# A change to a kernel

A Trainium2 kernel in raw Bass. Each change is traced through the code before it is run; then its result is given, and at the end why.

## The inputs

From the reference program:

~~~python
kernel_name = 'mk_gnn_resnorm_d4_gnn_r32_586bf6'
~~~

The reference program's inputs, by name, type and shape:

~~~text
x: float32 [3125, 128]
src: int32 [53125]
dst: int32 [53125]
edge_attr_128: float32 [53125, 128]
L0_gnn_eps1: float32 []
L0_gnn_w1a: float32 [128, 128]
L0_gnn_b1a: float32 [128]
L0_gnn_g1: float32 [128]
L0_gnn_bt1: float32 [128]
L0_gnn_w1b: float32 [128, 128]
L0_gnn_b1b: float32 [128]
L0_gnn_eps2: float32 []
L0_gnn_w2a: float32 [128, 128]
L0_gnn_b2a: float32 [128]
L0_gnn_g2: float32 [128]
L0_gnn_bt2: float32 [128]
L0_gnn_w2b: float32 [128, 128]
L0_gnn_b2b: float32 [128]
L1_gnn_msg_W1: float32 [384, 128]
L1_gnn_msg_b1: float32 [128]
L1_gnn_msg_W2: float32 [128, 128]
L1_gnn_msg_b2: float32 [128]
L1_gnn_upd_W1: float32 [256, 128]
L1_gnn_upd_b1: float32 [128]
L1_gnn_upd_W2: float32 [128, 128]
L1_gnn_upd_b2: float32 [128]
L1_gnn_ln_gamma: float32 [128]
L1_gnn_ln_beta: float32 [128]
L2_gnn_W1: float32 [3, 256, 256]
L2_gnn_b1: float32 [3, 256]
L2_gnn_gamma: float32 [3, 256]
L2_gnn_beta: float32 [3, 256]
L2_gnn_W2: float32 [3, 128, 256]
L2_gnn_b2: float32 [3, 128]
L3_gnn_W1: float32 [128, 128]
L3_gnn_b1: float32 [128]
L3_gnn_W2: float32 [128, 128]
L3_gnn_b2: float32 [128]
~~~

## The kernel

This version passes the check below. Parts that the changes do not touch are left out, as marked.

~~~python
from contextlib import ExitStack
import numpy as np
import concourse.bass as bass
from concourse import mybir
F32 = mybir.dt.float32
I32 = mybir.dt.int32
BF16 = mybir.dt.bfloat16
FP16 = mybir.dt.float16
FP8 = mybir.dt.float8e4
I8 = mybir.dt.int8
ALU = mybir.AluOpType
ACT = mybir.ActivationFunctionType
AX = mybir.AxisListType
D = 128
N_NODES = 3125
N_TILES = -(-N_NODES // D)
NP = N_TILES * D
# ... lines 18 to 21 left out
EP = NG * GE
WIN = 64
N_WIN = NP // WIN
# ... lines 25 to 28 left out
ADJ_WIN = 20
# ... lines 30 to 33 left out
SPILLS = 5
# ... lines 35 to 38 left out
N_LAYERS2 = 3
WIDE_FROM = WIN
HALVES = (slice(0, N_TILES // 2), slice(N_TILES // 2, N_TILES))
FIRST_ENDS = (512, 1024, 1536, 2048, 2432, 2752, NP)
NODES_PER_GROUP = N_NODES * GE / N_EDGES
FIRST_FROM = [-(-b // NODES_PER_GROUP) + 2 for b in FIRST_ENDS[:-1]] + [NG]
FIRST_FROM = [int(g) for g in FIRST_FROM]
FIRST_SPANS = list(zip((0,) + FIRST_ENDS[:-1], FIRST_ENDS))
N_FIRST = len(FIRST_ENDS)
def first_steps():
    last = N_FIRST - 1
    beside = [[] for _ in range(NG)]
    for b in range(last):
        steps = [(b, p, t) for p in (0, 1, 2, None) for t in range(N_TILES)]
        begin, end = FIRST_FROM[b] + 1, min(FIRST_FROM[b + 1] + 1, NG)
        for n, step in enumerate(steps):
# ... lines 55 to 69 left out
ONE_BY_ONE = ["consts", "loaded_sp", "loaded_gam", "loaded_act", "setup_to_pe", "setup_to_dve", "lane_set", "loaded_idx", "windows_set",
              "irregular_set", "act_done", "dve_done", "cleared",
              "e_relu", "idx_lo", "idx_hi", "idx_all", "oh_off", "oh_sq", "msg", "tabd_cast", "tabd_rest", "oh", "oh_x", "mm_x", "add_x", "pre_x", "adj_zero", "key_oh", "lane_sq", "lane_oh",
              "lane_mm", "deg_sum", "deg_mm", "deg_out", "adj_spill",
# ... lines 74 to 80 stand in the diff
         "pre_in": UNROLL, "pre_out": UNROLL, "adj_back": SPILLS}
class Turn:
    def __init__(self, bank, mm, free, out):
        self.bank, self.mm, self.free, self.out = bank, mm, free, out
# ... lines 85 to 91 left out
    def add(self, **counts):
        for name, k in counts.items():
            self.n[name] = self[name] + k
# ... lines 95 to 97 left out
    def turns(self, emptied_by):
        out = []
        for e in emptied_by:
            k = self.turn % 4
            self.turn += 1
            name = {"a": "turn_act", "d": "turn_dve"}[e]
            self.add(turn_mm=1, **{name: 1})
            out.append(Turn(k, self["turn_mm"], self.emptied[k], (name, self[name])))
            self.emptied[k] = out[-1].out
        return out
# ... lines 108 to 110 left out
        self.add(oh=NG, sc_mm=NG, sc_add=NG, oh_x=NG * (N_WIN - 1), mm_x=NG * (N_WIN - 1), add_x=NG * (N_WIN - 1))
    def windows(self):
        self.add(win_out=NG + 1, win_t=NG + 1, sc_add=LAG)
# ... lines 114 to 116 left out
        self.sem, self.n = sem, 0
    def did(self, ins):
        ins.then_inc(self.sem, 1)
        self.n += 1
        return self.n
def build(nc, x_n, x_t, e_t, src_g, idx_g, dst_p, dst_row, src_p, weights, cols, rows, eps, gammas, out):
    with ExitStack() as ctx:
        def sb(name, shape, dt=F32):
            return ctx.enter_context(nc.sbuf_tensor(name, shape, dt))
# ... lines 126 to 131 left out
        ident = sb("ident", [D, D])
        ident_h = sb("ident_h", [D, D], BF16)
        ones = sb("ones", [D, D])
        ones_h = sb("ones_h", [D, 1], FP16)
        eps_c = sb("eps_c", [D, 1])
        node_no = sb("node_no", [D, D])
        win_off = sb("win_off", [D, N_WIN])
        node_col_i = sb("node_col_i", [D, 1], I32)
        dst_rel = sb("dst_rel", [D, NG * GC])
        w0_i = sb("w0_i", [1, LAG + NG], I32)
# ... lines 142 to 147 stand in the diff
        deg, gam_row = deg_all[0:1, :], deg_all[:, 0:N_LAYERS2 * 2 * D]
        tA = sb("tA", [D, NP])
        tN = sb("tN", [D, N_TILES, 2 * D])
        part2 = sb("part2", [D, N_TILES, D], BF16)
        vec = sb("vec", [D, 4 * N_TILES])
# ... lines 153 to 166 left out
        def ring(shape, dt=F32, parts=D):
            at, n = used[0], int(np.prod(shape))
# ... lines 169 to 177 left out
        xT = ring([NP])
# ... lines 179 to 192 left out
        psum = ctx.enter_context(nc.psum_tensor("psum", [D, 8, 512], F32))
        banks, acc_ps, st_ps, x_ps = psum[:, 0:4, :], psum[:, 4:6, :], psum[:, 6, :], psum[:, 7, :]
# ... lines 195 to 224 left out
        S = {name: ctx.enter_context(nc.semaphore(name)) for name in names}
        def W(name):
            at, width = WEIGHTS[name]
            return w_all[:, at:at + width]
        def col(name):
            i = COLS.index(name)
            return col_all[:, i:i + 1]
        def row(name):
            i = ROWS.index(name)
            return row_all[:, i * D:(i + 1) * D]
        def blocks():
            return [(a, min(a + 512, NP)) for a in range(0, NP, 512)]
        def quads():
            return [(t0, min(4, N_TILES - t0)) for t0 in range(0, N_TILES, 4)]
# ... lines 239 to 241 left out
        N_BLOCKS = len(blocks())
        ALTERNATE = "adadada"
# ... lines 244 to 248 left out
        a0, a1 = acc[:, 0, :], acc[:, 1, :]
# ... lines 250 to 252 left out
        y3 = tN[:, :, 0:D]
# ... lines 254 to 257 left out
        sums1 = [(a0, D)]
        sums2 = [(a0, D), (a1, D)]
        node_sums = chan[:, 22:22 + N_BLOCKS]
        msg_col = chan[:, 30:31]
        chan_of = [chan[:, 2 * k:2 * k + 2] for k in range(10)]
# ... lines 263 to 270 stand in the diff
        def edge_ps(j):
            return banks[:, 2 * (j % 2):2 * (j % 2) + 2, :].rearrange("p b f -> p (b f)")
# ... lines 273 to 275 left out
        def count_again(T, first=False):
# ... lines 277 to 280 left out
            T.add(part_cast=6, part_rest=4, again_done=1, again_ready=1, sc_mm=NG, sc_add=NG, oh=NG, cleared=1, oh_x=NG * (N_WIN - 1), mm_x=NG * (N_WIN - 1),
                  add_x=NG * (N_WIN - 1), table_again=16)
            T.ring("slot_in", 16 * TRIPS)
            T.ring("rows_again", 16 * GC * TRIPS)
# ... lines 285 to 290 stand in the diff
            T.ring("slot_in", 64 * UNROLL // E_SLOTS * TRIPS)
            T.ring("rows_in", 16 * GC * TRIPS)
# ... lines 293 to 307 left out
        def idx_at(j, k):
            at = j % (UNROLL // 2) * GC
# ... lines 310 to 329 left out
        def sp_load_e(sp, T, g, j, of=None):
# ... lines 331 to 334 left out
        def e_value(T, i, j, loads=1):
# ... lines 336 to 352 left out
        def dve_wide(dve, T, wide, g, sums):
            with dve.If(wide > 0):
                with dve.Fori(1, N_WIN) as k:
                    at = g * (N_WIN - 1) + k
# ... lines 357 to 382 left out
        def pe_window(pe, T, g, j, halves):
            pe.wait_ge(S["oh"], T["oh"] + g + 1)
            pe.wait_ge(S["win_out"], T["win_out"] + g)
            for c in range(GC):
                at = (c % 2) * WIN
# ... lines 388 to 402 left out
        def dve_window(dve, T, a, w0, slot, halves):
            dve.wait_ge(S["win_t"], T["win_t"] + a - (LAG - 2))
            dve.wait_ge(S["sc_add"], T["sc_add"] + a)
            to = acc[:, 0:halves, bass.ds(w0, WIN)]
            dve.tensor_tensor(to, to, window_ps(slot)[:, 0:halves * WIN].rearrange("p (h n) -> p h n", h=halves), ALU.add
                              ).then_inc(S["sc_add"], 1)
        def dense_out(eng, T):
            for b, (lo, hi) in enumerate(blocks()):
                if b % 2 == 0 and eng is nc.scalar:
                    eng.wait_ge(S["block_mm"], T["block_mm"] + b + 1)
                    eng.activation(a0[:, lo:hi], psum[:, b, 0:hi - lo], ACT.Identity, scale=BYTES_PER_ONE).then_inc(S["block_a"], 1)
                if b % 2 == 1 and eng is nc.vector:
                    eng.wait_ge(S["block_mm"], T["block_mm"] + b + 1)
                    eng.tensor_scalar(a0[:, lo:hi], psum[:, b, 0:hi - lo], BYTES_PER_ONE, None, ALU.mult).then_inc(S["block_d"], 1)
        BLOCK_HALVES = (slice(0, 512 * (N_BLOCKS // 2)), slice(512 * (N_BLOCKS // 2), NP))
        def pe_product(pe, turns, terms, halves_of=None):
            for n_, (k, (a, b)) in enumerate(zip(turns, blocks())):
                if k.free:
                    pe.wait_ge(S[k.free[0]], k.free[1])
                if halves_of and n_ in (0, N_BLOCKS // 2):
                    pe.wait_ge(S[halves_of[0]], halves_of[1] + (2 if n_ else 1))
                for n, (lhs, rhs) in enumerate(terms):
                    mm = pe.matmul(banks[:, k.bank, 0:b - a], lhs, rhs[:, a:b], start=(n == 0), stop=(n == len(terms) - 1))
                mm.then_inc(S["turn_mm"], 1)
        def act_product(act, turns, to, func, bias, sums=None):
            for n, (k, (a, b)) in enumerate(zip(turns, blocks())):
                act.wait_ge(S["turn_mm"], k.mm)
                if sums is None:
                    act.activation(to[:, a:b], banks[:, k.bank, 0:b - a], func, bias=bias).then_inc(S["turn_act"], 1)
                else:
                    end = min(b, N_NODES)
                    if end < b:
# ... lines 435 to 446 stand in the diff
        def act_empty(act, turns, to, spans):
            for k, (t0, n) in zip(turns, spans):
                if k.out[0] == "turn_act":
                    act.wait_ge(S["turn_mm"], k.mm)
                    act.copy(*to(k.bank, t0, n)).then_inc(S["turn_act"], 1)
        def dve_empty(dve, turns, to, spans):
            for k, (t0, n) in zip(turns, spans):
                if k.out[0] == "turn_dve":
                    dve.wait_ge(S["turn_mm"], k.mm)
# ... lines 456 to 461 stand in the diff
            def pair(bank, t0, n):
                return tN[:, t0:t0 + n, at:at + width], banks[:, bank, 0:n * width].rearrange("p (t f) -> p t f", f=width)
            return pair
        def wait_turns(eng, turns):
            for name in ("turn_act", "turn_dve"):
# ... lines 467 to 476 stand in the diff
                mm.then_inc(S["turn_mm"], 1)
        def sp_table(sp, turns, table, width, at=0):
            stored = 0
            for n_, (t0, n) in enumerate(table_quads(width)):
                if t0 + n - stored >= 8 or t0 + n == N_TILES:
                    wait_turns(sp, turns[max(0, n_ - 1):n_ + 1])
                    sp.dma_start(table[stored * D:(t0 + n) * D, :].rearrange("(t p) f -> p t f", p=D),
                                 tN[:, stored:t0 + n, at:at + width]).then_inc(S["table_w"], 16)
                    stored = t0 + n
        def pe_program(pe):
# ... lines 487 to 501 left out
            def first_step(b, p, t):
# ... lines 503 to 510 left out
                else:
                    if t == 0:
                        pe.wait_ge(S["part_cast"], 2 * p + 2)
# ... lines 514 to 519 left out
            for g in range(NG):
# ... lines 521 to 530 left out
                for n, (b, p, t) in enumerate(BESIDE[g]):
                    if n == 0 or (p, t) == (0, 0):
                        pe.wait_ge(S["adj_add"], T["adj_add"] + 2 * FIRST_FROM[b])
                    first_step(b, p, t)
# ... lines 535 to 550 stand in the diff
                pe.wait_ge(S["cleared"], T["cleared"] + 1)
                if with_degrees:
                    pe.matmul(st_ps[:, 0:N_TILES], v_row[:, :], ones[0:1, 0:N_TILES], start=True, stop=False,
# ... lines 554 to 572 left out
            pe.matmul(x_ps[:, 0:1], ones[:, :], small[:, 14:15], start=True, stop=True).then_inc(S["bad_mm"], 1)
# ... lines 574 to 601 left out
                count_again(T)
            def gin(wa, wb, fold=False):
# ... lines 604 to 613 stand in the diff
            def turn_tA():
                product = T["turn_act"]
                pe_turn_tiles(pe, T.turns(ALTERNATE), lambda t: tA[:, t * D:(t + 1) * D], product)
            def turn_xN():
                pe.wait_ge(S["xn_ready"], T["xn_ready"] + 1)
                T.add(xn_ready=1)
                pe_turn_tiles(pe, T.turns(ALTERNATE), lambda t: xN[:, t, :])
            pe.wait_ge(S["again_done"], T["again_done"])
            pe.wait_ge(S["loaded_act"], 16 * 8)
            gin("w1a", "w1b")
            turn_tA()
            again(degrees=True)
            gin("w2a", "w2b", True)
            turn_tA()
            turn_xN()
            pe.wait_ge(S["xt_ready"], 1)
# ... lines 630 to 663 left out
            pe_turn_window(pe, T, NG, (NG + 1) % 2, 1)
            count_block1(T)
# ... lines 666 to 675 stand in the diff
                pe.wait_ge(S["pre"], T["pre"] + g - 1)
                for c in range(GC):
                    mm = pe.matmul(banks[:, 2 * (j % 2) + c // 2, (c % 2) * 256:(c % 2) * 256 + 256],
                                   e_ring[:, j % E_SLOTS, c * D:(c + 1) * D], W(f"ee{l}"), start=True, stop=True)
                mm.then_inc(S["ve_mm"], 1)
# ... lines 681 to 688 stand in the diff
                    mm = pe.matmul(st_ps[0:1, 0:2 * D], outdeg[:, t:t + 1], tN[:, t, :], start=(t == 0), stop=False)
                mm.then_inc(S["st_mm"], 1)
# ... lines 691 to 697 left out
                pe.matmul(st_ps[0:1, 0:2 * D], e_total[:, :], W(f"ee{l}"), start=False, stop=True).then_inc(S["st_mm"], 1)
# ... lines 699 to 707 left out
                pe.matmul(x_ps[:, 0:2 * D], ones[:, :], low_diag, start=True, stop=True).then_inc(S["spread_mm"], 1)
                pe.wait_ge(S["shift_ready"], T["shift_ready"] + 1)
                pe.matmul(x_ps[0:1, 2 * D:3 * D], SH[:, 0:1], W(f"eo_lo{l}"), start=True, stop=False)
                pe.matmul(x_ps[0:1, 2 * D:3 * D], SH[:, 1:2], W(f"eo_hi{l}"), start=False, stop=True).then_inc(S["vrow_mm"], 1)
# ... lines 712 to 721 left out
                pe_turn_window(pe, T, NG, (NG + 1) % 2, 2)
                count_sum2(T)
# ... lines 724 to 733 stand in the diff
                pe_product(pe, T.turns("a" * N_BLOCKS), [(W(w), a0)])
                turn_tA()
        def dve_program(dve):
            T = Tally()
            v = Steps(S["dve_done"])
            dve.wait_ge(S["consts"], 8)
            v.did(dve.tensor_copy(node_no[:, :], scratch[:, 512:640].bitcast(I32)))
# ... lines 741 to 746 stand in the diff
            dve.wait_ge(S["loaded_idx"], 16 * 2)
            dve.wait_ge(v.sem, v.did(dve.tensor_copy(dst_rel[:, :], dst_i)))
            big, neg = scratch[:, 0:NG * GC], scratch[:, 2560:2560 + NG * GC]
            dve.wait_ge(v.sem, v.did(dve.tensor_scalar(neg, dst_rel[:, :], 0.0, 4.0 * NP, ALU.is_lt, ALU.mult)))
# ... lines 751 to 759 left out
            dve.wait_ge(v.sem, v.did(dve.tensor_reduce(ends[:, 0:2], x_ps[0:NG, 0:2 * D].rearrange("p (k f) -> p k f", k=2), AX.X, ALU.min)))
            dve.wait_ge(v.sem, v.did(dve.tensor_reduce(ends[:, 2:4], x_ps[0:NG, 2 * D:4 * D].rearrange("p (k f) -> p k f", k=2), AX.X, ALU.max)))
            v.did(dve.tensor_tensor(small[0:NG, 1:2], ends[:, 0:1], ends[:, 1:2], ALU.min))
            v.did(dve.tensor_tensor(small[0:NG, 2:3], ends[:, 2:3], ends[:, 3:4], ALU.max))
            dve.wait_ge(v.sem, v.did(dve.tensor_tensor(small[0:NG, 24:26], ends[:, 2:4], ends[:, 0:2], ALU.subtract)))
            dve.wait_ge(v.sem, v.did(dve.tensor_tensor(small[0:NG, 3:4], small[0:NG, 2:3], small[0:NG, 1:2], ALU.subtract)))
            v.did(dve.tensor_scalar(small[0:NG, 24:26], small[0:NG, 24:26], float(ADJ_WIN), None, ALU.is_ge))
            dve.wait_ge(v.sem, v.did(dve.tensor_scalar(small[0:NG, 4:5], small[0:NG, 3:4], float(WIDE_FROM), None, ALU.is_ge)))
            line, early = small[0:NG, 27:28], small[0:NG, 30:31]
            dve.wait_ge(v.sem, v.did(dve.tensor_scalar(line, line, NODES_PER_GROUP, -2 * NODES_PER_GROUP, ALU.mult, ALU.add)))
            dve.wait_ge(v.sem, v.did(dve.tensor_scalar(early, small[0:NG, 1:2], line, 0.5, ALU.subtract, ALU.is_lt)))
# ... lines 771 to 814 left out
            def add_counts(g, j):
                for k in range(2):
                    start = dve.value_load(adj_at_i[0:1, bass.ds(2 * g + k, 1)], min_val=0, max_val=N_NODES - 1)
                    to = counts[:, :, bass.ds(start, ADJ_WIN)]
# ... lines 819 to 866 left out
            last.then_inc(S["signed"], 1)
            gather_again = dve.value_load(irregular[0:1, 0:1], min_val=0, max_val=4 * NG + 1)
            def sources(i, j):
                g = i * UNROLL + j
                at = lane_sq[:, 0, :]
# ... lines 872 to 879 left out
                dve.tensor_copy(at[:, 2 * GC:4 * GC], at[:, 0:2 * GC].bitcast(I32)).then_inc(S["src_step"], 1)
                dve.wait_ge(S["src_step"], 2 * g + 2)
                dve.tensor_tensor(lane_ring[:, 0, :, :], node_no[:, :].unsqueeze(1).to_broadcast([D, GC, D]),
                                  at[:, 2 * GC:3 * GC].unsqueeze(2).to_broadcast([D, GC, D]), ALU.is_equal)
                dve.tensor_tensor(lane_ring[:, 1, :, 0:N_TILES], node_no[:, 0:N_TILES].unsqueeze(1).to_broadcast([D, GC, N_TILES]),
                                  at[:, 3 * GC:4 * GC].unsqueeze(2).to_broadcast([D, GC, N_TILES]), ALU.is_equal
                                  ).then_inc(S["src_oh"], 1)
            def gathered(sums, with_sources=False):
                if with_sources:
                    dve.memset(v_row[:, :], 0.0)
                for array, m in sums:
                    v_ = dve.memset(array[0:m, :], 0.0)
                v_.then_inc(S["cleared"], 1)
                dve.wait_ge(S["cleared"], T["cleared"] + 1)
                dve.wait_ge(S["adj_spill"], 16 * SPILLS)
                if T["again_done"] > 1:
                    for k in range(SPILLS):
# ... lines 897 to 908 left out
            def not_gathered():
                for n, (name, k) in enumerate([("sc_mm", NG), ("sc_add", NG), ("oh", NG), ("cleared", 1)]
                                              + [(f"slot_in{j}", 16 * TRIPS) for j in range(UNROLL)]):
                    dve.memset(small[:, 32 + n:33 + n], 0.0).then_inc(S[name], k)
# ... lines 913 to 948 left out
            def turn_tA():
                turns = T.turns(ALTERNATE)
                dve_empty(dve, turns, to_nodes, quads())
                wait_turns(dve, turns)
            def again(src3, sources=False):
# ... lines 954 to 959 left out
                with dve.Else():
                    if sources:
                        for t in range(N_TILES):
                            dve.wait_ge(S["outdeg_set"], t)
                            dve.tensor_scalar(tN[:, :, D:2 * D], counts[:, t, :].rearrange("p (a b) -> p a b", b=D), 1.0, 0.0,
                                              ALU.mult, ALU.add, accum_out=outdeg[:, t:t + 1]).then_inc(S["outdeg_set"], 1)
                    not_gathered()
                    summed()
                dve.memset(small[:, 28:29], 0.0).then_inc(S["again_done"], 1)
                count_again(T)
            def norm(v3, tmp3):
                mean, var, std, inv = (vec[:, k * N_TILES:(k + 1) * N_TILES] for k in range(4))
                dve.wait_ge(v.sem, v.did(dve.tensor_reduce(mean, v3, AX.X, ALU.add)))
                dve.wait_ge(v.sem, v.did(dve.tensor_scalar(mean, mean, 1.0 / D, None, ALU.mult)))
                for h in HALVES:
                    dve.tensor_tensor(v3[:, h, :], v3[:, h, :], mean[:, h].unsqueeze(2).to_broadcast(
                        [D, h.stop - h.start, D]), ALU.subtract).then_inc(S["nrm_cent"], 1)
                for n, h in enumerate(HALVES):
                    dve.wait_ge(S["nrm_sq"], T["nrm_sq"] + n + 1)
                    last = dve.tensor_reduce(var[:, h], tmp3[:, h, :], AX.X, ALU.add)
                last.then_inc(S["nrm_var"], 1)
                dve.wait_ge(S["nrm_std"], T["nrm_std"] + 1)
                dve.wait_ge(v.sem, v.did(dve.reciprocal(inv, std)))
# ... lines 983 to 988 stand in the diff
                T.add(xn_ready=1)
            def turn_xN():
                turns = T.turns(ALTERNATE)
                dve.wait_ge(S["adj_spill"], 16 * SPILLS)
                dve_empty(dve, turns, to_xT, quads())
                wait_turns(dve, turns)
                dve.memset(xT[:, N_NODES:NP], 0.0).then_inc(S["xt_ready"], 1)
            dve.wait_ge(S["loaded_act"], 16 * 8)
            gin(0, tA, "g1", "bt1")
            turn_tA()
            again(y3, True)
            gin(1, tA, "g2", "bt2")
# ... lines 1001 to 1006 stand in the diff
            dve_empty(dve, T.turns(ALTERNATE), to_table(D), quads())
            for k, (t0, n) in zip(T.turns("d" * N_BLOCKS), quads()):
                dve.wait_ge(S["turn_mm"], k.mm)
                o, s = to_table(D, D)(k.bank, t0, n)
                dve.tensor_tensor(o, s, row("msg_b1").unsqueeze(1).to_broadcast([D, n, D]), ALU.add
                                  ).then_inc(S["turn_dve"], 1)
            dve.wait_ge(S["turn_act"], T["turn_act"])
            dve.wait_ge(S["turn_dve"], T["turn_dve"])
# ... lines 1015 to 1018 left out
            dve.memset(small[:, 0:1], 0.0).then_inc(S["pass_ready"], 1)
            def one_hot_T(i, j):
# ... lines 1021 to 1026 left out
                for k in range(2):
# ... lines 1028 to 1034 left out
                    dve.tensor_tensor(rest, of, part, ALU.subtract).then_inc(S["tabd_rest"], 1)
            def add1(i, j):
# ... lines 1037 to 1046 left out
                dve.tensor_tensor(a, a, banks[:, 2 * (j % 2), :].rearrange("p (c f) -> p c f", f=D),
                                  ALU.add).then_inc(S["pre"], 1)
                w0 = dve_window_start(dve, g - LAG)
# ... lines 1050 to 1055 stand in the diff
                for j in range(UNROLL):
                    one_hot_T(i, j + 1)
# ... lines 1058 to 1060 left out
                    one_hot_T(TRIPS - 1, j + 1)
                add1(TRIPS - 1, j)
# ... lines 1063 to 1077 stand in the diff
                dve_empty(dve, T.turns("adadadadadada"), to_table(2 * D), table_quads(2 * D))
                dve.wait_ge(S["turn_act"], T["turn_act"])
                dve.wait_ge(v.sem, v.n)
                dve.memset(small[:, 0:1], 0.0).then_inc(S["pass_ready"], 1)
                v.did(dve.memset(acc[:, 0, GC * 2 * D:NP], 0.0))
                v.did(dve.memset(acc[:, 1, :], 0.0))
                dve.wait_ge(v.sem, v.did(dve.tensor_scalar(SG, gam, 0.0, 2.0, ALU.is_ge, ALU.mult)))
                dve.wait_ge(v.sem, v.did(dve.tensor_scalar(SG, SG, -1.0, None, ALU.add)))
                v.did(dve.tensor_tensor(B1, SG, b1, ALU.mult))
                dve.wait_ge(v.sem, v.did(dve.tensor_tensor(AB, SG, gam, ALU.mult)))
                dve.wait_ge(v.sem, v.did(dve.tensor_scalar(AB, AB, TINY, None, ALU.max)))
                dve.wait_ge(v.sem, v.did(dve.reciprocal(PER, AB)))
                dve.wait_ge(v.sem, v.did(dve.tensor_tensor(PER, PER, bet, ALU.mult)))
                dve.wait_ge(v.sem, v.did(dve.tensor_scalar(PER, PER, -1.0, None, ALU.mult)))
# ... lines 1092 to 1154 left out
                dve.memset(small[:, 0:1], 0.0).then_inc(S["out_w_ready"], 1)
                for a in range(NG, NG + LAG):
                    dve_window(dve, T, a, dve_window_start(dve, a - LAG), (a + LAG) % 2, 2)
                count_sum2(T)
# ... lines 1159 to 1167 stand in the diff
                turn_tA()
            add_and_norm()
        def act_program(act):
# ... lines 1171 to 1174 left out
            for to, of in ins:
                act.dma_start(to, of).then_inc(S["loaded_act"], 16)
            act.wait_ge(S["loaded_sp"], 16 * 3)
            for h in HALVES:
                act.copy(parts[0][:, h, :], xN[:, h, :]).then_inc(S["part_cast"], 1)
            act.wait_ge(S["consts"], 8)
            act.wait_ge(S["lane_set"], 1)
            def lane_trips(lo, hi):
                with act.Fori(lo, hi) as i:
                    for j in range(UNROLL):
# ... lines 1185 to 1187 left out
                        for c in range(GC):
                            sq = act.activation(lane_sq[:, 0, c * D:(c + 1) * D], node_no[:, :], ACT.Square,
                                                bias=lane[:, bass.ds(g * GC + c, 1)])
# ... lines 1191 to 1225 left out
            def gin(ba, bb, func):
                c = chan
                act_product(act, T.turns("a" * N_BLOCKS), a1, ACT.Identity, col(ba), node_sums)
                act.wait_ge(S["turn_act"], T["turn_act"])
# ... lines 1230 to 1236 left out
                for h in BLOCK_HALVES:
                    act.activation(a0[:, h], a1[:, h], ACT.Relu, bias=c[:, 6:7], scale=c[:, 5:6]).then_inc(S["gin_hid"], 1)
# ... lines 1239 to 1244 stand in the diff
                wait_turns(act, turns)
            def turn_xN():
                act.wait_ge(S["adj_spill"], 16 * SPILLS)
                act_empty(act, T.turns(ALTERNATE), to_xT, quads())
            def again(src3, degrees=False):
                for h in HALVES:
                    act.copy(parts[0][:, h, :], src3[:, h, :]).then_inc(S["part_cast"], 1)
# ... lines 1252 to 1254 left out
                act.wait_ge(S["part_cast"], T["part_cast"] + 6)
# ... lines 1256 to 1263 left out
            def norm(v3, tmp3):
                mean, var, std, inv = (vec[:, k * N_TILES:(k + 1) * N_TILES] for k in range(4))
                for n, h in enumerate(HALVES):
                    act.wait_ge(S["nrm_cent"], T["nrm_cent"] + n + 1)
                    act.activation(tmp3[:, h, :], v3[:, h, :], ACT.Square).then_inc(S["nrm_sq"], 1)
                act.wait_ge(S["nrm_var"], T["nrm_var"] + 1)
                act.activation(std, var, ACT.Sqrt, bias=eps_c[:, 0:1], scale=1.0 / D).then_inc(S["nrm_std"], 1)
                count_norm(T)
# ... lines 1272 to 1315 left out
                    cast_tabd(TRIPS - 1, j + 1)
                silu1(TRIPS - 1, j, False)
# ... lines 1318 to 1328 stand in the diff
                act_empty(act, T.turns("adadadadadada"), to_table(2 * D), table_quads(2 * D))
                act.wait_ge(S["pass_ready"], T["pass_ready"] + 1)
# ... lines 1331 to 1336 left out
                def keep(i, j, store):
# ... lines 1338 to 1347 left out
                    act.activation(sq_ps, p, ACT.Square).then_inc(S["sq"], 1)
# ... lines 1349 to 1353 left out
                for j in range(UNROLL):
                    if j + 1 < UNROLL:
                        relu_e(TRIPS - 1, j + 1)
                    if j + 2 == UNROLL:
                        act.wait_ge(S["e_relu"], T["e_relu"] + NG)
                        act.activation(e_sums[:, :], e_sums[:, :], ACT.Identity, accum_out=e_total[:, :]).then_inc(S["e_total"], 1)
# ... lines 1360 to 1363 left out
                act.copy(sums_row[:, 0:2 * D], st_ps[0:1, 0:2 * D]).then_inc(S["stat_in"], 1)
                act.wait_ge(S["stat_var"], T["stat_var"] + 1)
                act.activation(CS, VAR, ACT.Sqrt, bias=eps_c[:, 0:1]).then_inc(S["stat_std"], 1)
                act.wait_ge(S["low_ready"], T["low_ready"] + 1)
                count_stats(T)
                with act.Fori(0, TRIPS) as i:
                    for j in range(UNROLL):
                        g = i * UNROLL + j
                        act.wait_ge(S["oh_off"], T["oh_off"] + g + 1)
                        act.activation(off_ring[:, j % 2, :], off_ring[:, j % 2, :], ACT.Square).then_inc(S["oh_sq"], 1)
# ... lines 1374 to 1376 left out
                        act.activation(oh_ring[:, j % OH_SLOTS, :, :].rearrange("p c n -> p (c n)"), off_ring[:, j % 2, :],
                                       ACT.Relu, bias=ones[:, 0:1], scale=-1.0).then_inc(S["oh"], 1)
# ... lines 1379 to 1391 stand in the diff
            norm(xN[:, :, :], y3)
        def pool_program(pool):
            T = Tally()
            for q, (name, k) in enumerate(PRIMED.items()):
                pool.memset(small[:, 16 + q:17 + q], 0.0).then_inc(S[name], k)
            pool.memset(small[:, 0:1], 0.0).then_inc(S["consts"], 1)
# ... lines 1398 to 1402 left out
            pool.memset(ones[:, :], 1.0).then_inc(S["consts"], 1)
            pool.memset(eps_c[:, :], EPS).then_inc(S["consts"], 1)
            pool.memset(ident[:, :], 0.0).then_inc(S["consts"], 1)
# ... lines 1406 to 1481 left out
        def sp_program(sp):
# ... lines 1483 to 1536 left out
            with sp.Fori(1, TRIPS) as i:
                for j in range(UNROLL):
# ... lines 1539 to 1548 stand in the diff
                sp_table(sp, T.turns("adadadadadada"), tab2, 2 * D)
                for j in range(UNROLL // 2, UNROLL):
# ... lines 1551 to 1563 left out
                with sp.Fori(1, TRIPS) as i:
                    for j in range(UNROLL):
                        g = i * UNROLL + j
                        sp.wait_ge(S["sc_mm"], T["sc_mm"] + g - (UNROLL - 1))
                        sp.nop(nofuse=True)
                        sp.dma_start(m_ring[j].rearrange("p c f -> p (c f)"),
# ... lines 1570 to 1586 stand in the diff
            sp.wait_ge(S["out_w"], 32)
        pool_program(nc.gpsimd)
# ... lines 1589 to 1592 left out
def kernel(**inputs):
# ... lines 1594 to 1602 left out
    src = padded(a["src"], (EP,), NP - 1).reshape(NG, GC, D)
# ... lines 1604 to 1640 left out
~~~

## The check

Each version is built for the chip and then run in the instruction-level simulator with its race detector on. The run must end, and the outputs must be finite and agree with the reference within bounds. A version can fail by a data race, a semaphore race, a deadlock, NaN or inf, wrong values, a read of memory that it has not written, or a refusal by the build. The simulator fills memory that was never written with NaN and refuses most reads of bytes that still belong to an earlier tile.

## Change 1, to the kernel above

~~~diff
--- before.py
+++ after.py
@@ -74,7 +74,7 @@
               "bad_lane", "bad_mm", "block_mm", "block_a", "block_d",
               "turn_mm", "turn_act", "turn_dve", "table_w", "table_again", "out_w",
               "part_cast", "part_rest", "again_ready", "again_done", "fold_turn", "fold_cols", "fold_mm", "folded", "gin_in", "gin_mean", "gin_coef", "gin_hid",
-              "nrm_cent", "nrm_sq", "nrm_var", "nrm_std", "xn_ready", "xt_ready", "acc_ready",
+              "lnw_ready", "nrm_cent", "nrm_sq", "nrm_var", "nrm_std", "xn_ready", "xt_ready", "acc_ready",
               "spread_diag", "spread_mm", "signed", "pass_ready", "stat_in", "stat_mm", "stat_var", "stat_std",
               "low_ready", "shift_ready", "vrow_mm", "st_mm", "outdeg_set", "e_total", "src_mm", "src_oh", "src_step", "out_w_ready"]
 RINGS = {"rows_in": UNROLL, "rows_again": UNROLL, "rows_x": UNROLL, "slot_in": E_SLOTS,
@@ -142,6 +142,8 @@
         any_wide = sb("any_wide", [1, 1], I32)
         small = sb("small", [D, 64])
         diag = sb("diag", [D, D])
+        centre = sb("centre", [D, D])
+        ln_cols = sb("ln_cols", [D, 3])
         xN = sb("xN", [D, N_TILES, D])
         acc = sb("acc", [D, 2, NP])
         deg_all = sb("deg_all", [D, NP])
@@ -263,8 +265,6 @@
         SG, AB, B1, MEAN, EX2, VAR, CS, SH, LOW, PER = chan_of
         def chan_cols(l):
             return [col_all[:, COLS.index(f"{k}{l}0"):COLS.index(f"{k}{l}0") + 2] for k in ("g", "bt", "b")]
-        def layer_func(l):
-            return ACT.Relu if l < N_LAYERS2 - 1 else ACT.Identity
         def window_ps(slot):
             return banks[:, 2 * slot + 1, 0:2 * WIN]
         sq_ps = acc_ps.rearrange("p b f -> p (b f)")
@@ -285,6 +285,8 @@
             T.banks_empty()
         def count_gin(T):
             T.add(gin_in=2, gin_mean=1, gin_coef=1, gin_hid=2)
+        def count_norm_cols(T):
+            T.add(nrm_sq=N_BLOCKS, nrm_cent=N_BLOCKS)
         def count_norm(T):
             T.add(nrm_cent=2, nrm_sq=2, nrm_var=1, nrm_std=1)
         def count_block1(T):
@@ -435,12 +437,20 @@
                         act.activation(to[:, end:b], banks[:, k.bank, end - a:b - a], func, bias=bias)
                     act.activation(to[:, a:end], banks[:, k.bank, 0:end - a], func, bias=bias, accum_out=sums[:, n:n + 1]
                                    ).then_inc(S["turn_act"], 1)
-        def pe_turn_tiles(pe, turns, tile, product=None):
+        def pe_columns(pe, turns, lhs, rhs, ready):
+            for n, (k, (a, b)) in enumerate(zip(turns, blocks())):
+                if k.free:
+                    pe.wait_ge(S[k.free[0]], k.free[1])
+                pe.wait_ge(S[ready[0]], ready[1] + n + 1)
+                pe.matmul(banks[:, k.bank, 0:b - a], lhs, rhs[:, a:b], start=True, stop=True).then_inc(S["turn_mm"], 1)
+        def pe_turn_tiles(pe, turns, tile, product=None, ready=None):
             for n_, (k, (t0, n)) in enumerate(zip(turns, quads())):
                 if k.free:
                     pe.wait_ge(S[k.free[0]], k.free[1])
                 if product is not None:
                     pe.wait_ge(S["turn_act"], product - N_BLOCKS + n_ + 1)
+                if ready is not None:
+                    pe.wait_ge(S[ready[0]], ready[1] + n_ + 1)
                 for q in range(n):
                     mm = pe.transpose(banks[:, k.bank, q * D:(q + 1) * D], tile(t0 + q), ident[:, :])
                 mm.then_inc(S["turn_mm"], 1)
@@ -456,6 +466,8 @@
                     dve.tensor_copy(*to(k.bank, t0, n)).then_inc(S["turn_dve"], 1)
         def to_nodes(bank, t0, n):
             return tN[:, t0:t0 + n, 0:D], banks[:, bank, 0:n * D].rearrange("p (t f) -> p t f", f=D)
+        def to_xN(bank, t0, n):
+            return xN[:, t0:t0 + n, :], banks[:, bank, 0:n * D].rearrange("p (t f) -> p t f", f=D)
         def to_xT(bank, t0, n):
             return xT[:, t0 * D:(t0 + n) * D], banks[:, bank, 0:n * D]
         def to_table(width, at=0):
@@ -467,10 +479,12 @@
                 last = [k.out[1] for k in turns if k.out[0] == name]
                 if last:
                     eng.wait_ge(S[name], last[-1])
-        def pe_table(pe, turns, src, rhs, width):
+        def pe_table(pe, turns, src, rhs, width, ready=None):
             for k, (t0, n) in zip(turns, table_quads(width)):
                 if k.free:
                     pe.wait_ge(S[k.free[0]], k.free[1])
+                if ready is not None:
+                    pe.wait_ge(S[ready[0]], ready[1] + (t0 + n - 1) * D // 512 + 1)
                 for q in range(n):
                     mm = pe.matmul(banks[:, k.bank, q * width:(q + 1) * width], src[:, (t0 + q) * D:(t0 + q + 1) * D],
                                    rhs, start=True, stop=True)
@@ -535,16 +549,17 @@
             count_first(T)
             def dense(back=False):
                 for step in range(3 * N_TILES):
-                    p, t = divmod(step, N_TILES)
-                    if t in (0, HALVES[1].start):
-                        pe.wait_ge(S["part_cast"], T["part_cast"] + 2 * p + (2 if t else 1))
+                    p, at = divmod(step, N_TILES)
+                    t = (at + N_TILES // SPILLS) % N_TILES if back and p == 0 else at
+                    if at == 0 or t == HALVES[1].start:
+                        pe.wait_ge(S["part_cast"], T["part_cast"] + 2 * p + (2 if at else 1))
                     if back and p == 0 and t % (N_TILES // SPILLS) == 0:
                         pe.wait_ge(S[f"adj_back{t // (N_TILES // SPILLS)}"], 16)
-                    if p == 0 and t == 0:
+                    if p == 0 and at == 0:
                         pe.wait_ge(S["adj_add"], T["adj_add"])
                     for b, (lo, hi) in enumerate(blocks()):
                         mm = pe.matmul(psum[:, b, 0:hi - lo], parts[p][:, t, :], adj[:, t, lo:hi],
-                                       start=(p == 0 and t == 0), stop=(p == 2 and t == N_TILES - 1))
+                                       start=(p == 0 and at == 0), stop=(p == 2 and t == N_TILES - 1))
                         if p == 2 and t == N_TILES - 1:
                             mm.then_inc(S["block_mm"], 1)
             def gathered(with_degrees):
@@ -604,10 +619,14 @@
                 pe_product(pe, T.turns("a" * N_BLOCKS), [(W(wa), a0)], ("gin_in", T["gin_in"]))
                 if fold:
                     pe.transpose(st_ps[:, 0:D], W("msg_2"), ident[:, :])
-                    pe.transpose(st_ps[:, D:2 * D], row("msg_b2"), ident[:, :]).then_inc(S["fold_turn"], 1)
+                    pe.transpose(st_ps[:, D:2 * D], row("msg_b2"), ident[:, :])
+                    pe.transpose(x_ps[:, 0:D], row("ln_g"), ident[:, :])
+                    pe.transpose(x_ps[:, D:2 * D], row("ln_b"), ident[:, :]).then_inc(S["fold_turn"], 1)
                 pe_product(pe, T.turns("a" * N_BLOCKS), [(W(wb), a0)], ("gin_hid", T["gin_hid"]))
                 if fold:
-                    pe.wait_ge(S["fold_cols"], 2)
+                    pe.wait_ge(S["fold_cols"], 4)
+                    pe.matmul(x_ps[:, 2 * D:2 * D + 1], centre[:, :], ln_cols[:, 1:2], start=True, stop=True)
+                    pe.matmul(x_ps[:, 2 * D + 1:2 * D + 2], centre[:, :], col("upd_b2"), start=True, stop=True)
                     pe.matmul(st_ps[:, 2 * D:3 * D], diag[:, :], W("upd_a"), start=True, stop=True)
                     pe.matmul(st_ps[0:1, 3 * D:4 * D], msg_col, W("upd_a"), start=True, stop=True).then_inc(S["fold_mm"], 1)
                 count_gin(T)
@@ -666,10 +685,13 @@
             pe.wait_ge(S["sc_add"], T["sc_add"])
             pe.wait_ge(S["folded"], 2)
             pe_product(pe, T.turns("a" * N_BLOCKS), [(W("upd_x"), xT), (W("msg_2"), a0), (row("msg_b2")[0:1, :], deg[:, :])])
-            pe.wait_ge(S["turn_act"], T["turn_act"])
-            pe_product(pe, T.turns("a" * N_BLOCKS), [(W("upd_2"), a1)])
-            turn_tA()
-            turn_xN()
+            product = T["turn_act"] - N_BLOCKS
+            pe_columns(pe, T.turns("d" * N_BLOCKS), W("upd_2"), a1, ("turn_act", product))
+            pe.wait_ge(S["lnw_ready"], 1)
+            pe_columns(pe, T.turns("a" * N_BLOCKS), ones[:, :], a0, ("nrm_sq", T["nrm_sq"]))
+            pe_columns(pe, T.turns("d" * N_BLOCKS), diag[:, :], tA, ("nrm_cent", T["nrm_cent"]))
+            count_norm_cols(T)
+            pe_columns(pe, T.turns("a" * N_BLOCKS), ones[:, :], a1, ("nrm_sq", T["nrm_sq"]))
             def edge2(l, i, j):
                 g = i * UNROLL + j
                 pe.wait_ge(S["e_relu"], T["e_relu"] + g + 1)
@@ -681,8 +703,10 @@
             for l in range(N_LAYERS2):
                 if l == 0:
                     pe.wait_ge(S["signed"], 1)
-                    pe.wait_ge(S["xt_ready"], 2)
-                pe_table(pe, T.turns("adadadadadada"), tA if l else xT, W(f"eh{l}"), 2 * D)
+                pe_table(pe, T.turns("adadadadadada"), tA if l else xT, W(f"eh{l}"), 2 * D,
+                         None if l else ("nrm_cent", T["nrm_cent"]))
+                if l == 0:
+                    count_norm_cols(T)
                 pe.wait_ge(S["pass_ready"], T["pass_ready"] + 1)
                 pe.wait_ge(S["outdeg_set"], N_TILES)
                 for t in range(N_TILES):
@@ -724,10 +748,12 @@
                 pe.wait_ge(S["out_w_ready"], T["out_w_ready"] + 1)
                 pe.wait_ge(S["acc_ready"], T["acc_ready"] + 1)
                 T.add(acc_ready=1, out_w_ready=1)
-                pe_product(pe, T.turns("a" * N_BLOCKS),
+                pe_product(pe, T.turns(("d" if l == N_LAYERS2 - 1 else "a") * N_BLOCKS),
                            [(W(f"eo_lo{l}"), a0), (W(f"eo_hi{l}"), a1), (v_row[:, :], deg[:, :])])
                 pe.wait_ge(S["turn_act"], T["turn_act"])
-            turn_tA()
+            pe_columns(pe, T.turns("a" * N_BLOCKS), ones[:, :], a0, ("nrm_sq", T["nrm_sq"]))
+            pe_turn_tiles(pe, T.turns(ALTERNATE), lambda t: tA[:, t * D:(t + 1) * D], ready=("nrm_cent", T["nrm_cent"]))
+            count_norm_cols(T)
             for n, w in enumerate(("sage1", "sage2")):
                 again(back=n == 0)
                 pe.wait_ge(S["again_done"], T["again_done"])
@@ -741,6 +767,7 @@
             v.did(dve.tensor_copy(key_no, scratch[:, 512:512 + ADJ_COLS].bitcast(I32)))
             v.did(dve.tensor_copy(win_off[:, :], scratch[:, 0:N_WIN].bitcast(I32)))
             v.did(dve.memset(ones_h[:, :], 1.0))
+            v.did(dve.tensor_scalar(centre[:, :], ident[:, :], 1.0 / D, None, ALU.subtract))
             v.did(dve.tensor_copy(ident_h[:, :], ident[:, :]))
             v.did(dve.tensor_copy(small[:, 27:28], node_col_i[:, :]))
             v.did(dve.tensor_tensor(fold[:, :], ident[:, 0:WIN], ident[:, WIN:2 * WIN], ALU.add))
@@ -983,6 +1010,22 @@
                 dve.wait_ge(S["nrm_cent"], T["nrm_cent"] + 2)
                 count_norm(T)
                 return dve.tensor_tensor(v3, v3, inv.unsqueeze(2).to_broadcast([D, N_TILES, D]), ALU.mult)
+            def add_columns(turns, to, bias, plus):
+                for k, (a, b) in zip(turns, blocks()):
+                    dve.wait_ge(S["turn_mm"], k.mm)
+                    if bias is None:
+                        add = dve.tensor_tensor(to[:, a:b], plus[:, a:b], banks[:, k.bank, 0:b - a], ALU.add)
+                    else:
+                        add = dve.scalar_tensor_tensor(out=to[:, a:b], in0=banks[:, k.bank, 0:b - a], scalar=bias,
+                                                       in1=plus[:, a:b], op0=ALU.add, op1=ALU.add)
+                    add.then_inc(S["turn_dve"], 1)
+            def scale_columns(turns, columns, std, to, nodes=NP):
+                for k, (a, b) in zip(turns, blocks()):
+                    end = min(b, nodes)
+                    dve.wait_ge(S["turn_act"], k.out[1])
+                    dve.wait_ge(v.sem, v.did(dve.reciprocal(std[:, a:b], std[:, a:b])))
+                    dve.tensor_tensor(to[:, a:end], columns[:, a:end], std[:, a:end], ALU.mult).then_inc(S["nrm_cent"], 1)
+                count_norm_cols(T)
             def add_and_norm():
                 dve.wait_ge(v.sem, v.did(dve.tensor_tensor(xN[:, :, :], xN[:, :, :], y3, ALU.add)))
                 norm(xN[:, :, :], y3).then_inc(S["xn_ready"], 1)
@@ -1001,6 +1044,8 @@
             dve.wait_ge(S["fold_turn"], 1)
             dve.tensor_copy(diag[:, :], st_ps[:, 0:D]).then_inc(S["fold_cols"], 1)
             dve.tensor_copy(msg_col, st_ps[:, D:D + 1]).then_inc(S["fold_cols"], 1)
+            for n in range(2):
+                dve.tensor_copy(ln_cols[:, n:n + 1], x_ps[:, n * D:n * D + 1]).then_inc(S["fold_cols"], 1)
             turn_tA()
             add_and_norm()
             turn_xN()
@@ -1050,6 +1095,18 @@
                 dve_wide(dve, T, wide, g, sums1)
                 dve_one_hot(dve, T, g, j)
                 dve_window(dve, T, g, w0, (j + LAG) % 2, 1)
+            dve.wait_ge(S["fold_mm"], 1)
+            dve.tensor_scalar(diag[:, :], centre[:, :], ln_cols[:, 0:1], None, ALU.mult)
+            v.did(dve.tensor_copy(ln_cols[:, 2:3], x_ps[:, 2 * D:2 * D + 1]))
+            v.did(dve.tensor_copy(col("upd_b2"), x_ps[:, 2 * D + 1:2 * D + 2]))
+            last_l = N_LAYERS2 - 1
+            for n, w in enumerate((W("upd_2"), W(f"eo_lo{last_l}"), W(f"eo_hi{last_l}"), row(f"eo_b{last_l}"))):
+                mean = vec[:, n:n + 1]
+                dve.wait_ge(v.sem, v.did(dve.tensor_reduce(mean, w, AX.X, ALU.add)))
+                dve.wait_ge(v.sem, v.did(dve.tensor_scalar(mean, mean, -1.0 / D, None, ALU.mult)))
+                v.did(dve.tensor_scalar(w, w, mean, None, ALU.add))
+            dve.wait_ge(v.sem, v.n)
+            dve.memset(small[:, 0:1], 0.0).then_inc(S["lnw_ready"], 1)
             one_hot_T(0, 0)
             dve.wait_ge(v.sem, v.did(dve.memset(a0, 0.0)))
             with dve.Fori(0, TRIPS - 1) as i:
@@ -1063,15 +1120,12 @@
             for a in range(NG, NG + LAG):
                 dve_window(dve, T, a, dve_window_start(dve, a - LAG), (a + LAG) % 2, 1)
             count_block1(T)
-            for _ in range(2):
-                T.turns("a" * N_BLOCKS)
-            turn_tA()
-            dve.wait_ge(v.sem, v.did(dve.tensor_tensor(y3, y3, xN[:, :, :], ALU.add)))
-            dve.wait_ge(v.sem, v.did(norm(y3, tN[:, :, D:2 * D])))
-            dve.wait_ge(v.sem, v.did(dve.tensor_tensor(y3, y3, row("ln_g").unsqueeze(1).to_broadcast([D, N_TILES, D]), ALU.mult)))
-            dve.wait_ge(v.sem, v.did(dve.tensor_tensor(y3, y3, row("ln_b").unsqueeze(1).to_broadcast([D, N_TILES, D]), ALU.add)))
-            add_and_norm()
-            turn_xN()
+            T.turns("a" * N_BLOCKS)
+            add_columns(T.turns("d" * N_BLOCKS), tA, col("upd_b2"), xT)
+            scale_columns(T.turns("a" * N_BLOCKS), tA, a1, tA)
+            add_columns(T.turns("d" * N_BLOCKS), a0, ln_cols[:, 2:3], xT)
+            scale_columns(T.turns("a" * N_BLOCKS), a0, tA, xT, N_NODES)
+            dve.wait_ge(S["nrm_cent"], T["nrm_cent"])
             for l in range(N_LAYERS2):
                 gam, bet, b1 = chan_cols(l)
                 v.did(dve.memset(sq_acc, 0.0))
@@ -1159,9 +1213,13 @@
                 dve.wait_ge(S["sc_add"], T["sc_add"])
                 dve.memset(small[:, 0:1], 0.0).then_inc(S["acc_ready"], 1)
                 T.add(acc_ready=1, out_w_ready=1)
-                wait_turns(dve, T.turns("a" * N_BLOCKS))
-            turn_tA()
-            add_and_norm()
+                if l < N_LAYERS2 - 1:
+                    wait_turns(dve, T.turns("a" * N_BLOCKS))
+            add_columns(T.turns("d" * N_BLOCKS), tA, None, xT)
+            scale_columns(T.turns("a" * N_BLOCKS), tA, a1, tA)
+            turns = T.turns(ALTERNATE)
+            dve_empty(dve, turns, to_xN, quads())
+            wait_turns(dve, turns)
             for n in range(2):
                 again(xN[:, :, :] if n == 0 else y3)
                 T.turns("a" * N_BLOCKS)
@@ -1239,6 +1297,16 @@
                 act_product(act, T.turns("a" * N_BLOCKS), tA, func, col(bb))
                 T.add(act_done=2)
                 count_gin(T)
+            def squares(turns, columns, to):
+                for n, (k, (a, b)) in enumerate(zip(turns, blocks())):
+                    act.wait_ge(S["turn_dve"], k.out[1])
+                    act.activation(to[:, a:b], columns[:, a:b], ACT.Square).then_inc(S["nrm_sq"], 1)
+            def deviations(turns, to):
+                for k, (a, b) in zip(turns, blocks()):
+                    act.wait_ge(S["turn_mm"], k.mm)
+                    act.activation(to[:, a:b], banks[:, k.bank, 0:b - a], ACT.Sqrt, bias=eps_c[:, 0:1], scale=1.0 / D
+                                   ).then_inc(S["turn_act"], 1)
+                count_norm_cols(T)
             def turn_tA():
                 turns = T.turns(ALTERNATE)
                 act_empty(act, turns, to_nodes, quads())
@@ -1318,11 +1386,10 @@
             act_window(act, T, NG, (NG + 1) % 2, 1)
             count_block1(T)
             act_product(act, T.turns("a" * N_BLOCKS), a1, ACT.Silu, col("upd_b1"))
-            act_product(act, T.turns("a" * N_BLOCKS), tA, ACT.Identity, col("upd_b2"))
-            turn_tA()
-            norm(y3, tN[:, :, D:2 * D])
-            norm(xN[:, :, :], y3)
-            turn_xN()
+            squares(T.turns("d" * N_BLOCKS), tA, a0)
+            deviations(T.turns("a" * N_BLOCKS), a1)
+            squares(T.turns("d" * N_BLOCKS), a0, a1)
+            deviations(T.turns("a" * N_BLOCKS), tA)
             for l in range(N_LAYERS2):
                 for half in range(2):
                     act_idx(act, half * UNROLL // 2, 1)
@@ -1379,13 +1446,15 @@
                         act_window(act, T, g, (j + 1) % 2, 2)
                 act_window(act, T, NG, (NG + 1) % 2, 2)
                 count_sum2(T)
-                act_product(act, T.turns("a" * N_BLOCKS), tA, layer_func(l), 0.0)
+                if l < N_LAYERS2 - 1:
+                    act_product(act, T.turns("a" * N_BLOCKS), tA, ACT.Relu, 0.0)
                 T.add(acc_ready=1, out_w_ready=1)
-            turn_tA()
-            norm(xN[:, :, :], y3)
+            squares(T.turns("d" * N_BLOCKS), tA, a0)
+            deviations(T.turns("a" * N_BLOCKS), a1)
+            turns = T.turns(ALTERNATE)
+            act_empty(act, turns, to_xN, quads())
+            wait_turns(act, turns)
             for n, b in enumerate(("sage_b1", "sage_b2")):
-                if n == 0:
-                    act.wait_ge(S["xn_ready"], 3)
                 again(xN[:, :, :] if n == 0 else y3)
                 act_product(act, T.turns("a" * N_BLOCKS), tA, ACT.Relu, col(b))
                 turn_tA()
@@ -1539,10 +1608,8 @@
                     g = i * UNROLL + j
                     load1(g, j)
             count_block1(T)
-            for _ in range(2):
-                T.turns("a" * N_BLOCKS)
-            for _ in range(2):
-                T.turns(ALTERNATE)
+            for emptied_by in "adada":
+                T.turns(emptied_by * N_BLOCKS)
             for l in range(N_LAYERS2):
                 for j in range(UNROLL // 2):
                     sp_load_e(sp, T, j, j, j + UNROLL)
@@ -1570,17 +1637,20 @@
                                      pre_dram[bass.ds(g, 1), :, :].rearrange("a p k -> (a p) k")
                                      ).then_inc(S[f"pre_in{j}"], 16)
                 count_sum2(T)
-                T.turns("a" * N_BLOCKS)
+                added = T.turns(("d" if l == N_LAYERS2 - 1 else "a") * N_BLOCKS)
+            T.turns("a" * N_BLOCKS)
             T.turns(ALTERNATE)
             sp.wait_ge(S["sc_add"], T["sc_add"])
-            for k in range(SPILLS):
+            for k in [*range(1, SPILLS), 0]:
+                if k == 0:
+                    wait_turns(sp, added)
                 part = slice(k * N_TILES // SPILLS, (k + 1) * N_TILES // SPILLS)
                 sp.dma_start(adj[:, part, :], adj_kept[:, part, :]).then_inc(S[f"adj_back{k}"], 16)
             for n in range(2):
                 again(xN[:, :, :] if n == 0 else y3)
                 T.turns("a" * N_BLOCKS)
                 T.turns(ALTERNATE)
-            sp.wait_ge(S["xn_ready"], 4)
+            sp.wait_ge(S["xn_ready"], 2)
             full = N_NODES // D
             sp.dma_start(out[0:full * D, :].rearrange("(t p) f -> p t f", p=D), xN[:, 0:full, :]).then_inc(S["out_w"], 16)
             sp.dma_start(out[full * D:N_NODES, :], xN[0:N_NODES - full * D, full, :]).then_inc(S["out_w"], 16)
~~~

### Trace

1. Hunks, in diff order.
- Semaphore `lnw_ready`; SBUF `centre` [128,128] and `ln_cols` [128,3]; `layer_func` removed.
- `count_norm_cols`: `nrm_sq` and `nrm_cent` +7 each (NP = 3200, so 7 blocks).
- `pe_columns`; `ready=` on `pe_turn_tiles` and `pe_table`; `to_xN`.
- `dense(back)`: tile order rotated by 5 in the first part.
- PE fold: two transposes into `x_ps` (bank 7), two one-column matmuls there, `fold_cols` 2 to 4.
- - PE update block: four `pe_columns` groups after the product; `xt_ready` 2 dropped; last layer empties by "d"; post-layer norm by columns.
- DVE: `centre`, `add_columns`, `scale_columns`, centring of weights, `lnw_ready`.
- ACT: `squares`, `deviations`; the two middle norms and the post-layer norm removed.
- SP: turn counts, order of `adj_back`, `xn_ready` 4 to 2.

2. `dense(back=True)`, p = 0: at = 0 gives t = 5, waiting `part_cast`+1 and `adj_back1`; at = 7 gives t = 12, waiting +2; at = 20 gives t = 0, waiting `adj_back0`. Tiles 12 to 24 come at 7 to 19, after the second wait. For p = 1, 2, t = at and the waits fall at 0 and 12. `start` holds at at = 0, `stop` at p = 2, t = 24. The order is sound.

3. Fold. Does bank 7 collide? PE transposes raise `fold_turn`; DVE copies bank 7 and raises `fold_cols` to 4; PE waits 4 before writing columns 256 and 257; DVE reads these after `dve.wait_ge(S["fold_mm"], 1)`. Matmuls complete in program order, so `fold_mm` on the last one covers the earlier two. `diag` is overwritten by DVE only after that wait, when its product has finished. Each access in the printed fold has an ordering wait.

4. Centred weights. PE reads `W("upd_2")` before `pe.wait_ge(S["lnw_ready"], 1)`. Is it written by then? DVE centres it before pass 1 and waits on `v.n`; PE has already waited for `sc_add`, which DVE raises in `dve_window` during and after that pass. The read is ordered.

5. Algebra: `centre` = I − 1/128; `upd_2` rows lose their output mean and `upd_b2` becomes centre·b, so `tA` has zero mean once the normalised xT is added. `diag` = centre row-scaled by `ln_g`; `ln_cols[:,2]` = centre·`ln_b`. The last layer's `eo_lo`, `eo_hi` and `eo_b` are centred likewise. The values agree with the two old norms.

6. Turns. PE: a, d, a, d, a (7 each), then the table's 13. DVE: a, add d, scale a, add d, scale a. ACT: product a, squares d, deviations a, squares d, deviations a. SP: "adada". All engines agree on banks. At the end each has d, a, ALTERNATE. Counts match.

7. Bases of `nrm_sq` and `nrm_cent`. Who has used these before? One `norm` runs ahead, in the `add_and_norm()` after gin 2; the `xn_ready` total of 2 (that one plus the last) fits this. In it DVE does two `.then_inc(S["nrm_cent"], 1)` and ACT two `.then_inc(S["nrm_sq"], 1)`. The semaphores therefore stand at 2 each. DVE and ACT record this by `count_norm(T)` inside their own `norm`.

8. What does PE's tally hold? Each program has its own tally (`T = Tally()` is printed for DVE and pool). PE had no wait on `nrm_*` before. Its printed `turn_xN` only does `T.add(xn_ready=1)`, `gin` only `count_gin(T)`, and the diff adds only `count_norm_cols(T)`. No printed PE line calls `count_norm`. PE lines 630 to 663 and the Tally body are left out; on the printed lines PE's base is 0 against a true value of 2.

9. First consequence. `pe_columns(pe, ..., ones[:, :], a0, ("nrm_sq", T["nrm_sq"]))` waits for 1, 2, 3, ..., 7. ACT's `squares` carry the semaphore 2 → 3 (block 0), 4 (block 1), ..., 9 (block 6). The waits for blocks 0 and 1 are met at once; block 2 waits for 3, meaning only square 0; block 6 waits for 7, meaning square 4. Every wait is two blocks short.

10. Does the bank wait close it? The ones-product for block 0 is turn 7 of this group; its bank was last used by d turn 3, so `k.free` waits for `add_columns` block 3 in `turn_dve`. ACT's square of block 0 waits on `turn_dve` of block 0, but nothing makes DVE's block 3 add wait for ACT's square. `lnw_ready` is long since 1. PE's read of `a0[:, 0:512]` is unordered with ACT's write `to[:, a:b]`. For later blocks, `k.free` on a turns 0 to 2 (blocks 4 to 6) waits for `turn_act` of deviations 0 to 2. On ACT these follow all seven squares, and for those blocks the gap closes. Blocks 0 to 3 stay open.

11. The same shortage elsewhere. `diag` @ `tA` waits `nrm_cent` 1..7 where scaling reaches 3..9; block 0's bank wait is `turn_act` of deviation 3, which does not cover DVE's in-place scaling of block 0. After `count_norm_cols` PE's base is 7, true 9: the second ones-product and the table for l = 0 wait for 8 first, already met. The table can read `xT` before `scale_columns` writes it. The final `ones` @ `a0` and `pe_turn_tiles(..., ready=("nrm_cent", ...))` are short by two as well.

12. Remaining places. Deviations overwrite `a1` only after `turn_mm` of a later turn, so PE's `upd_2` reads have finished. The second add overwrites `a0` after the `diag` product, which follows the ones-products on PE. `adj_back0` waits for the last adds, the final readers of xT; where xT lies in the ring is left out. No cycle is visible, since the short waits only let PE run early.

13. Weighing. The layout, turns and algebra hold. The flaw is PE's norm tally, two behind the semaphores, leaving PE's read of `a0` beside ACT's write without order. The forecast is a data race there, first met in the column norm after the update block; wrong values could follow but would be met later. The doubt is an unseen PE line that counts the first norm.

Verdict before the run: it fails with a data race (chance of passing: 27 in 100).

### Result

The version failed with a data race.

~~~text
RaceCondition: Single-core race (core 0)
READ(acc) without proper synchronization with prior op WRITE(acc) which is Activation instruction #1179, but this READ is only synchronized with Activation instructions through #1178.
Prior Instruction I-6068 : ACT Activation wait:S[turn_dve]>=20 out=[dt.float32@acc_set:[[6400, 128], [1, 512]]] in=[dt.float32@tA_set:[[3200, 128], [1, 512]], 0, 1, 0] func=ActivationFunctionType.Square  update:S[nrm_sq]++1
Current Instruction I-19921 :  PE Matmult wait:S[nrm_sq]>=1 out=[dt.float32@psum_set+512:[[4096, 128], [1, 512]]] in=[dt.float32@acc_set:[[6400, 128], [1, 512]], dt.float32@ones_set:[[128, 128], [1, 128]]] start_tensor_calc=True stop_tensor_calc=True tile_size=(128, 128) tile_position=(0, 0)  update:S[turn_mm]++1
~~~

## Trying a fix

Steps 8 to 10 found this fault: `wait:S[nrm_sq]>=1` on Matmult I-19921 shows PE's base of 0, while the first norm left 2, so square I-6068 into `acc` is uncovered. PE needs one `count_norm(T)` before the columns, which also mends every `nrm_cent` wait of step 11.

~~~diff
--- before.py
+++ after.py
@@ -686,4 +686,5 @@
             pe.wait_ge(S["folded"], 2)
             pe_product(pe, T.turns("a" * N_BLOCKS), [(W("upd_x"), xT), (W("msg_2"), a0), (row("msg_b2")[0:1, :], deg[:, :])])
+            count_norm(T)
             product = T["turn_act"] - N_BLOCKS
             pe_columns(pe, T.turns("d" * N_BLOCKS), W("upd_2"), a1, ("turn_act", product))
~~~

With the base at 2, block n waits for n + 3, exactly its own square or scaling. `count_norm_cols(T)` then carries PE to 9 and 16, as on DVE and ACT, so the table and the post-layer norm are covered too. The added `nrm_var` and `nrm_std` counts are not waited on by any printed PE line. The stricter waits close no visible cycle. The risk is a second fault behind this one, such as the place of `xT` beside the restored adjacency, in left-out lines. Chance of passing: 79 in 100.

The patched version passed the check.

The run confirms that the missing count on PE was what the check reported, and that no second fault shows behind it; the patched version was not run on a chip. The patch cures the fault: each column wait now covers its own square or scaling, with no order beyond that, and every part of the change stays. An equal place for the line is PE's `turn_xN`, beside `T.add(xn_ready=1)`.

## Why change 1 failed

The deciding rule, from the code, is that a wait on a running count needs a base that holds every earlier increment. Before the change, the printed lines needed no such base on PE: DVE and ACT exchanged the norm's counts between themselves, and PE met its results through `xn_ready` and `xt_ready`.

A chip could be harmed: the Trainium skill's architecture overview says engines meet only through semaphores, so PE could multiply stale `a0`. Not run there.

The trace in hindsight. The forecast was right, and steps 8 to 10 decided it: the message names the pair that they name. Step 8 rested partly on left-out PE lines and the unseen Tally body; the wait value of 1 settles that doubt. Step 7's placing of the first norm is printed for DVE in the change's context lines; ACT's matching call stands in left-out lines, and the patched version, which adds 2 and passes, agrees with it. The further short waits of step 11 share the missing count, and the same line mends them. Where xT lies stays unprinted, but the patched version passed with the order of `adj_back` left as the change made it.

To carry over. When a change gives an engine its first wait on a semaphore that other engines already raise, check that this engine's own tally counts every earlier increment, since a base that is too low makes the wait pass early.
